# Separate gather buffer for the first block, and the second hidden layer deferred by one block, with the first block peeled out of the TensorE and VectorE loops

A Trainium2 kernel in raw Bass, reviewed for correctness before it was run.

## The reference

~~~python
import numpy as np
import jax
import jax.numpy as jnp
def _softmax(x, axis=-1):
    return jax.nn.softmax(x, axis=axis)
def _gelu(x):
    return jax.nn.gelu(x, approximate=True)
def _silu(x):
    return jax.nn.silu(x)
def _sigmoid(x):
    return jax.nn.sigmoid(x)
def _layernorm(x, axis=-1, eps=1e-05):
    m = jnp.mean(x, axis=axis, keepdims=True)
    v = jnp.var(x, axis=axis, keepdims=True)
    return (x - m) / jnp.sqrt(v + eps)
def _scatter_add(tgt, idx, src, axis=0):
    return tgt.at[idx].add(src)
def _segment_sum(src, seg, n):
    return jax.ops.segment_sum(src, seg, n)
kernel_name = 'mk_dlrm_tower_d1_rec_r8_3512b1'
def setup_inputs(seed: int=0):
    np.random.seed(seed)
    _w = jnp.asarray
    def _rec_inputs():
        import jax
        import jax.numpy as jnp
        _tk = jax.random.key(seed)
        ids = jnp.stack([jax.random.randint(jax.random.fold_in(_tk, 200 + f), (512,), 0, v, jnp.int32) for f, v in enumerate([125000, 1250, 1000, 12500, 12500, 1250, 1000, 1000, 1000, 1250, 1000, 1000, 1250, 1250, 1000, 1250, 12500, 12500, 1000, 1000, 12500, 1250, 1250, 1000, 1250, 1000])], axis=1)
        tbl_0 = 0.05 * jax.random.normal(jax.random.fold_in(_tk, 500 + 0), (125000, 128), jnp.float32)
        tbl_1 = 0.05 * jax.random.normal(jax.random.fold_in(_tk, 500 + 1), (1250, 128), jnp.float32)
        tbl_2 = 0.05 * jax.random.normal(jax.random.fold_in(_tk, 500 + 2), (1000, 128), jnp.float32)
        tbl_3 = 0.05 * jax.random.normal(jax.random.fold_in(_tk, 500 + 3), (12500, 128), jnp.float32)
        tbl_4 = 0.05 * jax.random.normal(jax.random.fold_in(_tk, 500 + 4), (12500, 128), jnp.float32)
        tbl_5 = 0.05 * jax.random.normal(jax.random.fold_in(_tk, 500 + 5), (1250, 128), jnp.float32)
        tbl_6 = 0.05 * jax.random.normal(jax.random.fold_in(_tk, 500 + 6), (1000, 128), jnp.float32)
        tbl_7 = 0.05 * jax.random.normal(jax.random.fold_in(_tk, 500 + 7), (1000, 128), jnp.float32)
        tbl_8 = 0.05 * jax.random.normal(jax.random.fold_in(_tk, 500 + 8), (1000, 128), jnp.float32)
        tbl_9 = 0.05 * jax.random.normal(jax.random.fold_in(_tk, 500 + 9), (1250, 128), jnp.float32)
        tbl_10 = 0.05 * jax.random.normal(jax.random.fold_in(_tk, 500 + 10), (1000, 128), jnp.float32)
        tbl_11 = 0.05 * jax.random.normal(jax.random.fold_in(_tk, 500 + 11), (1000, 128), jnp.float32)
        tbl_12 = 0.05 * jax.random.normal(jax.random.fold_in(_tk, 500 + 12), (1250, 128), jnp.float32)
        tbl_13 = 0.05 * jax.random.normal(jax.random.fold_in(_tk, 500 + 13), (1250, 128), jnp.float32)
        tbl_14 = 0.05 * jax.random.normal(jax.random.fold_in(_tk, 500 + 14), (1000, 128), jnp.float32)
        tbl_15 = 0.05 * jax.random.normal(jax.random.fold_in(_tk, 500 + 15), (1250, 128), jnp.float32)
        tbl_16 = 0.05 * jax.random.normal(jax.random.fold_in(_tk, 500 + 16), (12500, 128), jnp.float32)
        tbl_17 = 0.05 * jax.random.normal(jax.random.fold_in(_tk, 500 + 17), (12500, 128), jnp.float32)
        tbl_18 = 0.05 * jax.random.normal(jax.random.fold_in(_tk, 500 + 18), (1000, 128), jnp.float32)
        tbl_19 = 0.05 * jax.random.normal(jax.random.fold_in(_tk, 500 + 19), (1000, 128), jnp.float32)
        tbl_20 = 0.05 * jax.random.normal(jax.random.fold_in(_tk, 500 + 20), (12500, 128), jnp.float32)
        tbl_21 = 0.05 * jax.random.normal(jax.random.fold_in(_tk, 500 + 21), (1250, 128), jnp.float32)
        tbl_22 = 0.05 * jax.random.normal(jax.random.fold_in(_tk, 500 + 22), (1250, 128), jnp.float32)
        tbl_23 = 0.05 * jax.random.normal(jax.random.fold_in(_tk, 500 + 23), (1000, 128), jnp.float32)
        tbl_24 = 0.05 * jax.random.normal(jax.random.fold_in(_tk, 500 + 24), (1250, 128), jnp.float32)
        tbl_25 = 0.05 * jax.random.normal(jax.random.fold_in(_tk, 500 + 25), (1000, 128), jnp.float32)
        _rk = jax.random.fold_in(_tk, 7)
        r_dense_features = -0.000292821 + 1.00034 * jax.random.normal(jax.random.fold_in(_rk, 101), (512, 128), jnp.float32)
        W_top1 = 0.0405887 * jax.random.normal(jax.random.fold_in(_tk, 801), (607, 512), jnp.float32)
        W_top2 = 0.0441942 * jax.random.normal(jax.random.fold_in(_tk, 802), (512, 256), jnp.float32)
        W_top3 = 0.0625 * jax.random.normal(jax.random.fold_in(_tk, 803), (256, 1), jnp.float32)
        b_top1 = jnp.zeros((512,), jnp.float32)
        b_top2 = jnp.zeros((256,), jnp.float32)
        return (r_dense_features, ids, tbl_0, tbl_1, tbl_2, tbl_3, tbl_4, tbl_5, tbl_6, tbl_7, tbl_8, tbl_9, tbl_10, tbl_11, tbl_12, tbl_13, tbl_14, tbl_15, tbl_16, tbl_17, tbl_18, tbl_19, tbl_20, tbl_21, tbl_22, tbl_23, tbl_24, tbl_25, W_top1, b_top1, W_top2, b_top2, W_top3)
    r_dense_features, ids, tbl_0, tbl_1, tbl_2, tbl_3, tbl_4, tbl_5, tbl_6, tbl_7, tbl_8, tbl_9, tbl_10, tbl_11, tbl_12, tbl_13, tbl_14, tbl_15, tbl_16, tbl_17, tbl_18, tbl_19, tbl_20, tbl_21, tbl_22, tbl_23, tbl_24, tbl_25, W_top1, b_top1, W_top2, b_top2, W_top3 = _rec_inputs()
    def _L0_rec_setup():
        import jax, jax.numpy as jnp
        import numpy as np
        F = 26
        _TRIU_I, _TRIU_J = np.triu_indices(F + 1, k=1)
        key = jax.random.key(seed)
        k1, k2 = jax.random.split(key)
        B, D = (4096, 128)
        dense_features = jax.random.normal(k1, (B, D), dtype=jnp.float32)
        sparse_features = jax.random.normal(k2, (B, F, D), dtype=jnp.float32)
        return {'dense_features': dense_features, 'sparse_features': sparse_features}
    _L0_rec_all = _L0_rec_setup()
    _L0_rec_in = {k: v for k, v in _L0_rec_all.items() if k in ()}
    del _L0_rec_all
    return {'r_dense_features': r_dense_features, 'ids': ids, 'tbl_0': tbl_0, 'tbl_1': tbl_1, 'tbl_2': tbl_2, 'tbl_3': tbl_3, 'tbl_4': tbl_4, 'tbl_5': tbl_5, 'tbl_6': tbl_6, 'tbl_7': tbl_7, 'tbl_8': tbl_8, 'tbl_9': tbl_9, 'tbl_10': tbl_10, 'tbl_11': tbl_11, 'tbl_12': tbl_12, 'tbl_13': tbl_13, 'tbl_14': tbl_14, 'tbl_15': tbl_15, 'tbl_16': tbl_16, 'tbl_17': tbl_17, 'tbl_18': tbl_18, 'tbl_19': tbl_19, 'tbl_20': tbl_20, 'tbl_21': tbl_21, 'tbl_22': tbl_22, 'tbl_23': tbl_23, 'tbl_24': tbl_24, 'tbl_25': tbl_25, 'W_top1': W_top1, 'b_top1': b_top1, 'W_top2': W_top2, 'b_top2': b_top2, 'W_top3': W_top3}
def reference(r_dense_features, ids, tbl_0, tbl_1, tbl_2, tbl_3, tbl_4, tbl_5, tbl_6, tbl_7, tbl_8, tbl_9, tbl_10, tbl_11, tbl_12, tbl_13, tbl_14, tbl_15, tbl_16, tbl_17, tbl_18, tbl_19, tbl_20, tbl_21, tbl_22, tbl_23, tbl_24, tbl_25, W_top1, b_top1, W_top2, b_top2, W_top3):
    import jax
    import jax.numpy as jnp
    def _L0_rec_ref(dense_features, sparse_features):
        import jax, jax.numpy as jnp
        import numpy as np
        F = 26
        _TRIU_I, _TRIU_J = np.triu_indices(F + 1, k=1)
        combined = jnp.concatenate([dense_features[:, None, :], sparse_features], axis=1)
        interactions = jnp.einsum('bfd,bgd->bfg', combined, combined)
        interactions_flat = interactions[:, _TRIU_I, _TRIU_J]
        return jnp.concatenate([dense_features, interactions_flat], axis=1)
    e = jnp.stack([tbl_0[ids[:, 0]], tbl_1[ids[:, 1]], tbl_2[ids[:, 2]], tbl_3[ids[:, 3]], tbl_4[ids[:, 4]], tbl_5[ids[:, 5]], tbl_6[ids[:, 6]], tbl_7[ids[:, 7]], tbl_8[ids[:, 8]], tbl_9[ids[:, 9]], tbl_10[ids[:, 10]], tbl_11[ids[:, 11]], tbl_12[ids[:, 12]], tbl_13[ids[:, 13]], tbl_14[ids[:, 14]], tbl_15[ids[:, 15]], tbl_16[ids[:, 16]], tbl_17[ids[:, 17]], tbl_18[ids[:, 18]], tbl_19[ids[:, 19]], tbl_20[ids[:, 20]], tbl_21[ids[:, 21]], tbl_22[ids[:, 22]], tbl_23[ids[:, 23]], tbl_24[ids[:, 24]], tbl_25[ids[:, 25]]], axis=1)
    z = _L0_rec_ref(r_dense_features, e)
    z = z.reshape(z.shape[0], -1)
    h = jnp.concatenate([z, r_dense_features], axis=1)
    h = jnp.maximum(h @ W_top1 + b_top1, 0.0)
    h = jnp.maximum(h @ W_top2 + b_top2, 0.0)
    y = h @ W_top3
    return y
_drawn_inputs = setup_inputs
def setup_inputs(seed=0):
    import zlib
    import numpy as np
    out = dict(_drawn_inputs(seed))
    spreads = {'b_top1': (0.0, 0.1), 'b_top2': (0.0, 0.1)}
    factors = {}
    for name, (base, spread) in spreads.items():
        noise = np.random.default_rng([zlib.crc32(name.encode()), seed]).standard_normal(out[name].shape)
        drawn = base * np.exp(spread * noise) if base else spread * noise
        out[name] = jnp.asarray(drawn.astype(out[name].dtype))
    for name, factor in factors.items():
        out[name] = (out[name] * factor).astype(out[name].dtype)
    return out
~~~

## The kernel before

This version passed the check below.

~~~python
from contextlib import ExitStack
import concourse.bass as bass
from concourse import mybir
F32 = mybir.dt.float32
F32R = mybir.dt.float32r
I32 = mybir.dt.int32
ALU = mybir.AluOpType
ACT = mybir.ActivationFunctionType
P = 128
D = 128
BATCH = 512
BLOCKS = BATCH // P
LAST = BLOCKS - 1
TABLES = 26
SLOTS = TABLES + 1
PAD = 32
REPEATED = PAD - SLOTS
Q = 4
QUADRANTS = (
    (22, slice(6, 13, 2), slice(21, 25)),
    (13, slice(23, 27), slice(17, 21)),
    (22, slice(5, 12, 2), slice(23, 30, 2)),
    (13, slice(22, 32, 3), slice(13, 17)),
)
CHUNKS = 4
HID1, HID2 = 512, 256
NC1 = HID1 // P
SELECTED = (2, 6, 7, 8, 10, 11, 14)
GATHERED = tuple(t for t in range(TABLES) if t not in SELECTED)
SEL = len(SELECTED)
EARLY = SEL + 1
SEL_ROWS = 1024
KSEL = SEL_ROWS // P
HALF = KSEL // 2
FIRST_QUARTER_AT = SEL - 3
WARM_UP = 5
K_DVE = [KSEL - 1 - i % 2 for i in range(SEL)]
NG = len(GATHERED)
QUARTERS = 4
QS = P // QUARTERS
PER_TILE = QS // Q
TILES = QUARTERS
PER_DMA = P // QS
REST = NG % PER_DMA
def pair_places():
    slot = [*range(SLOTS), *range(REPEATED)]
    places = {}
    for q, (head, *columns) in enumerate(QUADRANTS):
        heads, tails = [range(PAD)[c] for c in columns]
        for k in range(CHUNKS):
            for row in range(PAD):
                f, g = sorted((slot[row], slot[(heads if row < head else tails)[k]]))
                if f != g:
                    places.setdefault((f, g), (PAD * q + row, k))
    assert len(places) == SLOTS * (SLOTS - 1) // 2
    return places
def gather_plan():
    whole = NG - REST
    plan = []
    for quarter in range(QUARTERS):
        s = quarter * QS
        gathers = []
        if quarter == 0 and REST % 2:
            gathers.append((NG - 1, 1, s, P))
        if quarter % 2 == 0 and REST >= 2:
            gathers.append((whole, 2, s, 2 * QS))
        gathers += [(t, PER_DMA, s, QS) for t in range(0, whole, PER_DMA)]
        first = (len(gathers) + 1) // 2
        plan += [gathers[:first], gathers[first:]]
    return plan
def merged(gathers):
    out = []
    for m, (t, n, s, ns) in enumerate(gathers):
        if out and out[-1][3:] == (n, s, ns) and out[-1][2] + n * out[-1][1] == t:
            out[-1] = (out[-1][0], out[-1][1] + 1, *out[-1][2:])
        else:
            out.append((m, 1, t, n, s, ns))
    return out
PLAN = gather_plan()
NGRP = len(PLAN)
assert NGRP == 2 * QUARTERS and max(map(len, PLAN)) <= 4
HALF_GRPS = QUARTERS
GATHERS = sum(len(group) for group in PLAN)
FIRST_GATHER = [sum(len(group) for group in PLAN[:i]) for i in range(NGRP)]
def build(nc, numbers_d, sel_ids_d, ident_d, dense_t_d, sel_tbl_d, tables_d,
          w1_pairs_d, w1_dense_d, b1_d, w2_d, b2_d, w3_d, y_d):
    ctx = ExitStack()
    with ctx:
        def sb(name, shape, dt=F32):
            return ctx.enter_context(nc.sbuf_tensor(name, shape, dt))
        def ps(name, shape):
            return ctx.enter_context(nc.psum_tensor(name, shape, F32))
        def sem(name):
            return ctx.enter_context(nc.semaphore(name))
        numbers = sb("numbers", [P, 2 * BLOCKS * GATHERS + KSEL], I32)
        ids = numbers[:, 0:BLOCKS * GATHERS]
        base = numbers[:, BLOCKS * GATHERS:2 * BLOCKS * GATHERS]
        row_number = numbers[:, 2 * BLOCKS * GATHERS:]
        idx = sb("idx", [P, BLOCKS * GATHERS], I32)
        sel_ids = sb("sel_ids", [P, SEL, BATCH], I32)
        row_id = sb("row_id", [P, KSEL])
        ident = sb("ident", [P, P])
        sel_tbl = [sb(f"sel_tbl{i}", [P, KSEL, D]) for i in range(SEL)]
        tbl_hi = [sb(f"tbl_hi{i}", [P, KSEL, D], F32R) for i in range(2)]
        tbl_lo = [sb(f"tbl_lo{i}", [P, KSEL, D], F32R) for i in range(2)]
        onehot = [sb(f"onehot{i}", [P, KSEL, BATCH], F32R) for i in range(2)]
        early = sb("early", [P, EARLY, BATCH])
        rows = sb("rows", [P, GATHERS, D])
        feat_t = sb("feat_t", [P, P, PAD])
        pairs = sb("pairs", [P, CHUNKS, P])
        w1_pairs = sb("w1_pairs", [P, CHUNKS, HID1])
        w1_dense2 = sb("w1_dense2", [P, 2, HID1])
        w1_dense = sb("w1_dense", [P, HID1])
        b1 = sb("b1", [P, NC1])
        w2 = sb("w2", [P, NC1, HID2])
        b2 = sb("b2", [P, HID2])
        w3 = sb("w3", [P, HID2])
        hid1_t = sb("hid1_t", [P, NC1, P])
        hid2 = sb("hid2", [P, HID2])
        hid2_w3 = sb("hid2_w3", [P, HID2])
        ones = sb("ones", [P, HID2])
        distance = sb("distance", [P, BATCH])
        y = sb("y", [P, BLOCKS])
        ps_tr = [ps(f"ps_tr{i}", [P, 4, P]) for i in range(2)]
        ps_gram = [ps(f"ps_gram{i}", [P, 2, 512]) for i in range(2)]
        ps_l1 = [ps(f"ps_l1{i}", [P, 2, 256]) for i in range(2)]
        sel_bank = [i % 4 for i in range(SEL - 1)] + [3]
        ps_sel = [ps_gram[bank // 2][:, bank % 2, :] for bank in sel_bank]
        ps_l2_last = ps_tr[0][:, 0:2, :]
        ps_l2 = ps_gram[1][:, 0, 0:HID2]
        numbers_in = sem("numbers_in")
        idx_ready = sem("idx_ready")
        row_id_set = sem("row_id_set")
        sel_ids_in = [sem(f"sel_ids_in{i}") for i in range(SEL)]
        first_half_in = sem("first_half_in")
        first_half_hi = sem("first_half_hi")
        sel_tbl_in = [sem(f"sel_tbl_in{i}") for i in range(SEL)]
        ident_in = sem("ident_in")
        dense_in = sem("dense_in")
        w1_dense_in = sem("w1_dense_in")
        w1_in = sem("w1_in")
        w2_in = sem("w2_in")
        b1_in = sem("b1_in")
        w3_in = sem("w3_in")
        rows_in = [sem(f"rows_in{i}") for i in range(NGRP)]
        repeats_feat = sem("repeats_feat")
        ones_set = sem("ones_set")
        tails_dve = sem("tails_dve")
        tails_act = sem("tails_act")
        hid2_biased = sem("hid2_biased")
        distance_done = sem("distance_done")
        w1_dense_sum = sem("w1_dense_sum")
        hi_done = sem("hi_done")
        lo_done = sem("lo_done")
        onehot_dve = sem("onehot_dve")
        onehot_act = sem("onehot_act")
        sel_done = sem("sel_done")
        early_psum = sem("early_psum")
        early_feat = sem("early_feat")
        last_early_feat = sem("last_early_feat")
        tr_done = sem("tr_done")
        feat_dve = sem("feat_dve")
        feat_act = sem("feat_act")
        half_gram_done = sem("half_gram_done")
        gram_done = sem("gram_done")
        pairs_dve = sem("pairs_dve")
        pairs_act = sem("pairs_act")
        l1_done = sem("l1_done")
        hid1_act = sem("hid1_act")
        hid1_dve = sem("hid1_dve")
        l2_done = sem("l2_done")
        y_done = sem("y_done")
        out_done = sem("out_done")
        block = ctx.enter_context(nc.Block())
        def pairs_out(engine, copy, tile, quads, tails_sem, tails_count, halves=slice(0, 2)):
            src = ps_gram[tile % 2][:, halves, :].rearrange("p h (n j g) -> p h n j g", j=Q, g=PAD)
            dst = pairs[:, :, tile * QS:(tile + 1) * QS].rearrange("p k (h n j) -> p h n j k", h=2, j=Q)[:, halves]
            for q, (_, _, tails) in enumerate(QUADRANTS):
                for j in quads:
                    last = copy(dst[PAD * q:PAD * (q + 1), :, :, j, :],
                                src[PAD * j:PAD * (j + 1), :, :, j, tails])
            last.then_inc(tails_sem, 1)
            engine.wait_ge(tails_sem, tails_count)
            for q, (head, heads, _) in enumerate(QUADRANTS):
                for j in quads:
                    last = copy(dst[PAD * q:PAD * q + head, :, :, j, :],
                                src[PAD * j:PAD * j + head, :, :, j, heads])
            return last
        @block.sync
        def _(sp):
            sp.dma_start(numbers[:], numbers_d).then_inc(numbers_in, 16)
            for i in range(SEL):
                if i == FIRST_QUARTER_AT:
                    sp.dma_start(ident[:], ident_d).then_inc(ident_in, 16)
                sp.dma_start(sel_ids[:, i, :], sel_ids_d[i, :].partition_broadcast(P)).then_inc(sel_ids_in[i], 16)
                if i == 0:
                    sp.dma_start(sel_tbl[i][:, 0:HALF], sel_tbl_d[i][:, 0:HALF]).then_inc(first_half_in, 16)
                    sp.dma_start(sel_tbl[i][:, HALF:KSEL], sel_tbl_d[i][:, HALF:KSEL]).then_inc(sel_tbl_in[i], 16)
                else:
                    sp.dma_start(sel_tbl[i][:], sel_tbl_d[i]).then_inc(sel_tbl_in[i], 16)
            sp.dma_start(early[:, 0, :], dense_t_d).then_inc(dense_in, 16)
            sp.dma_start(w1_dense2[:], w1_dense_d).then_inc(w1_dense_in, 16)
            sp.dma_start(w1_pairs[:], w1_pairs_d).then_inc(w1_in, 16)
            sp.dma_start(b1[:], b1_d).then_inc(b1_in, 16)
            sp.dma_start(w2[:], w2_d).then_inc(w2_in, 16)
            sp.dma_start(b2[:], b2_d.partition_broadcast(P)).then_inc(w3_in, 16)
            sp.dma_start(w3[:], w3_d.partition_broadcast(P)).then_inc(w3_in, 16)
            sp.wait_ge(y_done, BLOCKS)
            sp.dma_start(y_d, y[:]).then_inc(out_done, 16)
            sp.wait_ge(out_done, 16)
        def feat_out(copy, i):
            for m, count, t0, n, s0, ns in merged(PLAN[i]):
                g = EARLY + t0
                last = copy(feat_t[:, s0:s0 + ns, g:g + n * count].rearrange("d s f -> d f s"),
                            ps_tr[i % 2][:, m:m + count, :].rearrange("d m (f s) -> d (m f) s", f=n))
            return last
        @block.gpsimd
        def _(pool):
            pool.wait_ge(numbers_in, 16)
            nc.gpsimd.tensor_tensor(idx[:], ids, base, ALU.add).then_inc(idx_ready, 1)
            pool.wait_ge(idx_ready, 1)
            for c in range(BLOCKS):
                for i, gathers in enumerate(PLAN):
                    if c >= 1:
                        pool.wait_ge(tr_done, (c - 1) * NGRP + i + 1)
                    for n in range(FIRST_GATHER[i], FIRST_GATHER[i] + len(gathers)):
                        col = c * GATHERS + n
                        pool.indirect_dma_start(
                            out=rows[:, n, :], out_offset=None, in_=tables_d,
                            in_offset=bass.IndirectOffsetOnAxis(ap=idx[:, col:col + 1], axis=0),
                        ).then_inc(rows_in[i], 16)
        @block.tensor
        def _(pe):
            def transposes(c, i):
                quarter = i // 2
                pe.wait_ge(rows_in[i], (c + 1) * (16 * len(PLAN[i])))
                if not (isinstance(c, int) and c * HALF_GRPS + quarter == 0):
                    pe.wait_ge(feat_act if i % 2 else feat_dve, c * HALF_GRPS + quarter)
                for m in range(len(PLAN[i])):
                    last = nc.tensor.transpose(ps_tr[i % 2][:, m, :], rows[:, FIRST_GATHER[i] + m, :], ident[:])
                last.then_inc(tr_done, 1)
            def quarter_transposes(c, quarter):
                transposes(c, 2 * quarter)
                transposes(c, 2 * quarter + 1)
            def gram(c, tile, half_too=False):
                pe.wait_ge(feat_dve, c * HALF_GRPS + (tile + 1))
                pe.wait_ge(feat_act, c * HALF_GRPS + (tile + 1))
                if tile == 0:
                    pe.wait_ge(early_feat, c + 1)
                    pe.wait_ge(repeats_feat, c + 1)
                    pe.wait_ge(last_early_feat, c + 1)
                if tile >= 2:
                    pe.wait_ge(pairs_dve, c * TILES + (tile - 1))
                    pe.wait_ge(pairs_act, c * TILES + (tile - 1))
                for n in range(PER_TILE):
                    s = tile * QS + n * Q
                    half, m = divmod(n, PER_TILE // 2)
                    last = nc.tensor.matmul(
                        ps_gram[tile % 2][:, half, m * P:(m + 1) * P],
                        feat_t[:, s:s + Q, :].rearrange("d s f -> d (s f)"),
                        feat_t[:, s:s + Q, :].rearrange("d s f -> d (s f)"), start=True, stop=True)
                    if half_too and n == PER_TILE // 2 - 1:
                        last.then_inc(half_gram_done, 1)
                last.then_inc(gram_done, 1)
            def hidden1_dense(c):
                for h in range(NC1):
                    nc.tensor.matmul(ps_l1[h // 2][:, h % 2, 0:P], w1_dense[:, h * P:(h + 1) * P],
                                     early[:, 0, bass.ts(c, P)], start=(h % 2 == 0), stop=False,
                                     skip_group_check=True)
            def hidden1_pairs(c):
                pe.wait_ge(pairs_dve, (c + 1) * TILES)
                pe.wait_ge(pairs_act, (c + 1) * TILES)
                for h in range(NC1):
                    for k in range(CHUNKS):
                        last = nc.tensor.matmul(ps_l1[h // 2][:, h % 2, 0:P], w1_pairs[:, k, h * P:(h + 1) * P],
                                                pairs[:, k, :], start=False, stop=(k == CHUNKS - 1),
                                                skip_group_check=True)
                    if h % 2 == 1:
                        last.then_inc(l1_done, 1)
            def hidden2(c):
                for h in range(NC1):
                    if h == 0:
                        pe.wait_ge(hid1_act, c + 1)
                    if h == 2:
                        pe.wait_ge(hid1_dve, c + 1)
                    last = nc.tensor.matmul(ps_l2, hid1_t[:, h, :], w2[:, h, :], start=(h == 0), stop=(h == NC1 - 1))
                last.then_inc(l2_done, 1)
            def last_hidden2_bias():
                nc.tensor.matmul(ps_l2_last, ones[0:1, 0:P], b2[0:1, :], start=True, stop=False)
            def last_hidden2():
                pe.wait_ge(hid1_act, BLOCKS)
                for h in range(NC1):
                    if h == 2:
                        pe.wait_ge(hid1_dve, BLOCKS)
                    last = nc.tensor.matmul(ps_l2_last, hid1_t[:, h, :], w2[:, h, :], start=False, stop=(h == NC1 - 1))
                last.then_inc(l2_done, 1)
            pe.wait_ge(ones_set, 1)
            for _ in range(WARM_UP):
                nc.tensor.matmul(ps_tr[1][:, 0:2, :], ones[:, 0:P], ones[:], start=True, stop=True)
            for i in range(SEL):
                if i == FIRST_QUARTER_AT:
                    pe.wait_ge(ident_in, 16)
                    quarter_transposes(0, 0)
                if i == 0:
                    pe.wait_ge(first_half_hi, 1)
                else:
                    pe.wait_ge(hi_done, i + 1)
                if sel_bank[i] in sel_bank[:i]:
                    pe.wait_ge(sel_done, i - sel_bank[:i][::-1].index(sel_bank[i]))
                for k in range(KSEL):
                    if i == 0 and k == HALF:
                        pe.wait_ge(hi_done, 1)
                    if k < K_DVE[i]:
                        pe.wait_ge(onehot_dve, sum(K_DVE[:i]) + k + 1)
                    else:
                        pe.wait_ge(onehot_act, i * KSEL + k - sum(K_DVE[:i + 1]) + 1)
                    nc.tensor.matmul(ps_sel[i], tbl_hi[i % 2][:, k, :], onehot[i % 2][:, k, :],
                                     start=(k == 0), stop=False)
                if i == SEL - 1:
                    quarter_transposes(0, 1)
                pe.wait_ge(lo_done, i + 1)
                for k in range(KSEL):
                    last = nc.tensor.matmul(ps_sel[i], tbl_lo[i % 2][:, k, :], onehot[i % 2][:, k, :],
                                            start=False, stop=(k == KSEL - 1))
                last.then_inc(early_psum, 1)
            gram(0, 0)
            pe.wait_ge(sel_done, SEL)
            pe.wait_ge(dense_in, 16)
            pe.wait_ge(w1_dense_sum, 1)
            pe.wait_ge(w1_in, 16)
            pe.wait_ge(w2_in, 16)
            pe.wait_ge(w3_in, 32)
            with pe.Fori(0, BLOCKS - 1) as c:
                quarter_transposes(c, 2)
                gram(c, 1)
                quarter_transposes(c, 3)
                gram(c, 2)
                gram(c, 3)
                hidden1_dense(c)
                quarter_transposes(c + 1, 0)
                hidden1_pairs(c)
                quarter_transposes(c + 1, 1)
                hidden2(c)
                gram(c + 1, 0)
            c = BLOCKS - 1
            quarter_transposes(c, 2)
            gram(c, 1)
            gram(c, 2)
            quarter_transposes(c, 3)
            gram(c, 3, half_too=True)
            hidden1_dense(c)
            last_hidden2_bias()
            hidden1_pairs(c)
            last_hidden2()
        @block.scalar
        def _(act):
            def repeated_slots(c):
                nc.scalar.copy(feat_t[:, :, SLOTS:PAD].rearrange("d s f -> d f s"),
                               early[:, 0:REPEATED, bass.ts(c, P)]).then_inc(repeats_feat, 1)
            def early_slots(c):
                nc.scalar.copy(feat_t[:, :, 0:SEL].rearrange("d s f -> d f s"),
                               early[:, 0:SEL, bass.ts(c, P)]).then_inc(early_feat, 1)
            def last_selected_slot(source):
                nc.scalar.copy(feat_t[:, :, SEL], source).then_inc(last_early_feat, 1)
            def gathered_slots(c, quarter):
                for i in (2 * quarter, 2 * quarter + 1):
                    if i % 2 == 1:
                        act.wait_ge(tr_done, c * NGRP + (i + 1))
                        feat_out(nc.scalar.copy, i).then_inc(feat_act, 1)
            def interactions(c, tile):
                act.wait_ge(gram_done, c * TILES + (tile + 1))
                pairs_out(act, nc.scalar.copy, tile, (0, 1), tails_act, c * TILES + (tile + 1)).then_inc(pairs_act, 1)
            def last_interactions():
                tile, count = TILES - 1, BLOCKS * TILES
                act.wait_ge(half_gram_done, 1)
                pairs_out(act, nc.scalar.copy, tile, (0, 1), tails_act, count, slice(0, 1))
                act.wait_ge(gram_done, count)
                pairs_out(act, nc.scalar.copy, tile, (0, 1), tails_act, count + 1, slice(1, 2)).then_inc(pairs_act, 1)
            def second_half(c):
                gathered_slots(c, 2)
                interactions(c, 1)
                gathered_slots(c, 3)
                interactions(c, 2)
                if isinstance(c, int):
                    last_interactions()
                else:
                    interactions(c, 3)
            def hidden1(c):
                act.wait_ge(l1_done, c * 2 + 1)
                for h in range(2):
                    last = nc.scalar.activation(hid1_t[:, h, :], ps_l1[0][:, h, 0:P], ACT.Relu, bias=b1[:, h:h + 1])
                last.then_inc(hid1_act, 1)
            for i in range(SEL):
                if i == FIRST_QUARTER_AT + 2:
                    gathered_slots(0, 0)
                if i == 0:
                    act.wait_ge(first_half_in, 16)
                    nc.scalar.copy(tbl_hi[i][:, 0:HALF], sel_tbl[i][:, 0:HALF]).then_inc(first_half_hi, 1)
                    act.wait_ge(sel_tbl_in[i], 16)
                    nc.scalar.copy(tbl_hi[i][:, HALF:KSEL], sel_tbl[i][:, HALF:KSEL]).then_inc(hi_done, 1)
                else:
                    act.wait_ge(sel_tbl_in[i], 16)
                    if i >= 2:
                        act.wait_ge(early_psum, i - 1)
                    nc.scalar.copy(tbl_hi[i % 2][:], sel_tbl[i][:]).then_inc(hi_done, 1)
                act.wait_ge(row_id_set, 1)
                act.wait_ge(sel_ids_in[i], 16)
                for k in range(K_DVE[i], KSEL):
                    n = i * KSEL + k - sum(K_DVE[:i + 1])
                    if n >= 1:
                        act.wait_ge(onehot_act, n)
                    nc.scalar.activation(distance[:], sel_ids[:, i, :], ACT.Abs, bias=row_id[:, k:k + 1],
                                         scale=-1.0).then_inc(distance_done, 1)
                    act.wait_ge(distance_done, n + 1)
                    nc.scalar.activation(onehot[i % 2][:, k, :], distance[:], ACT.Relu, bias=1.0,
                                         scale=-1.0).then_inc(onehot_act, 1)
                if i >= 1:
                    act.wait_ge(early_psum, i)
                    nc.scalar.copy(early[:, i, :], ps_sel[i - 1]).then_inc(sel_done, 1)
            act.wait_ge(dense_in, 16)
            act.wait_ge(sel_done, REPEATED - 1)
            repeated_slots(0)
            act.wait_ge(sel_done, SEL - 1)
            act.wait_ge(dense_in, 16)
            early_slots(0)
            act.wait_ge(early_psum, SEL)
            last_selected_slot(ps_sel[SEL - 1][:, 0:P])
            nc.scalar.copy(early[:, SEL, :], ps_sel[SEL - 1]).then_inc(sel_done, 1)
            act.wait_ge(sel_done, SEL)
            act.wait_ge(b1_in, 16)
            gathered_slots(0, 1)
            interactions(0, 0)
            with act.Fori(0, BLOCKS - 1) as c:
                second_half(c)
                repeated_slots(c + 1)
                early_slots(c + 1)
                last_selected_slot(early[:, SEL, bass.ts(c + 1, P)])
                gathered_slots(c + 1, 0)
                hidden1(c)
                gathered_slots(c + 1, 1)
                interactions(c + 1, 0)
            second_half(LAST)
            hidden1(BLOCKS - 1)
        @block.vector
        def _(dve):
            def gathered_slots(c, quarter):
                for i in (2 * quarter, 2 * quarter + 1):
                    if i % 2 == 0:
                        dve.wait_ge(tr_done, c * NGRP + (i + 1))
                        feat_out(nc.vector.tensor_copy, i).then_inc(feat_dve, 1)
            nc.vector.memset(ones[:], 1.0).then_inc(ones_set, 1)
            dve.wait_ge(numbers_in, 16)
            nc.vector.tensor_copy(row_id[:], row_number).then_inc(row_id_set, 1)
            dve.wait_ge(row_id_set, 1)
            for i in range(SEL):
                if i == FIRST_QUARTER_AT + 2:
                    gathered_slots(0, 0)
                dve.wait_ge(sel_ids_in[i], 16)
                if i >= 2:
                    dve.wait_ge(early_psum, i - 1)
                for k in range(K_DVE[i]):
                    nc.vector.tensor_scalar(onehot[i % 2][:, k, :], sel_ids[:, i, :], row_id[:, k:k + 1],
                                            None, ALU.is_equal).then_inc(onehot_dve, 1)
                dve.wait_ge(hi_done, i + 1)
                nc.vector.tensor_tensor(tbl_lo[i % 2][:], sel_tbl[i][:], tbl_hi[i % 2][:].bitcast(F32),
                                        ALU.subtract).then_inc(lo_done, 1)
            def interactions(c, tile):
                dve.wait_ge(gram_done, c * TILES + (tile + 1))
                pairs_out(dve, nc.vector.tensor_copy, tile, (2, 3), tails_dve, c * TILES + (tile + 1)).then_inc(pairs_dve, 1)
            def last_interactions():
                tile, count = TILES - 1, BLOCKS * TILES
                dve.wait_ge(half_gram_done, 1)
                pairs_out(dve, nc.vector.tensor_copy, tile, (2, 3), tails_dve, count, slice(0, 1))
                dve.wait_ge(gram_done, count)
                pairs_out(dve, nc.vector.tensor_copy, tile, (2, 3), tails_dve, count + 1, slice(1, 2)).then_inc(pairs_dve, 1)
            def second_half(c):
                gathered_slots(c, 2)
                interactions(c, 1)
                gathered_slots(c, 3)
                interactions(c, 2)
                if isinstance(c, int):
                    last_interactions()
                else:
                    interactions(c, 3)
            def hidden1(c):
                dve.wait_ge(l1_done, c * 2 + 2)
                for h in range(2, 4):
                    last = nc.vector.tensor_scalar(hid1_t[:, h, :], ps_l1[1][:, h % 2, 0:P], b1[:, h:h + 1], 0.0,
                                                   ALU.add, ALU.max)
                last.then_inc(hid1_dve, 1)
            def output(c):
                dve.wait_ge(l2_done, c + 1)
                nc.vector.tensor_tensor(hid2[:], ps_l2, b2[:], ALU.add).then_inc(hid2_biased, 1)
                dve.wait_ge(hid2_biased, c + 1)
                nc.vector.scalar_tensor_tensor(out=hid2_w3[:], in0=hid2[:], scalar=0.0, in1=w3[:], op0=ALU.max,
                                               op1=ALU.mult, accum_out=y[:, bass.ts(c, 1)]).then_inc(y_done, 1)
            gathered_slots(0, 1)
            dve.wait_ge(w1_dense_in, 16)
            nc.vector.tensor_tensor(w1_dense[:], w1_dense2[:, 0, :], w1_dense2[:, 1, :],
                                    ALU.add).then_inc(w1_dense_sum, 1)
            dve.wait_ge(b1_in, 16)
            dve.wait_ge(w3_in, 32)
            interactions(0, 0)
            with dve.Fori(0, BLOCKS - 1) as c:
                second_half(c)
                gathered_slots(c + 1, 0)
                hidden1(c)
                output(c)
                gathered_slots(c + 1, 1)
                interactions(c + 1, 0)
            second_half(LAST)
            hidden1(BLOCKS - 1)
            dve.wait_ge(l2_done, BLOCKS)
            nc.vector.scalar_tensor_tensor(out=hid2_w3[:].rearrange("s (a b) -> s a b", a=2), in0=ps_l2_last,
                                           scalar=0.0, in1=w3[:].rearrange("s (a b) -> s a b", a=2), op0=ALU.max,
                                           op1=ALU.mult, accum_out=y[:, LAST:BLOCKS]).then_inc(y_done, 1)
def kernel(**inputs):
    import numpy as np
    import concourse.bacc as bacc
    from concourse.bass_utils import run_bass_kernel_spmd
    nc = bacc.Bacc("TRN2", target_bir_lowering=False, num_devices=1)
    arrays = {}
    def give(name, a):
        name = "in_" + name
        arrays[name] = np.ascontiguousarray(a)
        return nc.dram_tensor(name, arrays[name].shape, mybir.dt.from_np(arrays[name].dtype),
                              kind="ExternalInput").ap()
    ids = np.asarray(inputs["ids"])
    dense = np.asarray(inputs["r_dense_features"])
    w1 = np.asarray(inputs["W_top1"])
    slot_feature = [0] + [1 + t for t in SELECTED] + [1 + t for t in GATHERED]
    tri_i, tri_j = np.triu_indices(SLOTS, k=1)
    pair_row = {(int(i), int(j)): D + n for n, (i, j) in enumerate(zip(tri_i, tri_j))}
    w1_pairs = np.zeros((P, CHUNKS, HID1), w1.dtype)
    for (f, g), (row, chunk) in pair_places().items():
        i, j = sorted((slot_feature[f], slot_feature[g]))
        w1_pairs[row, chunk] = w1[pair_row[i, j]]
    sel_tbl = np.zeros((SEL, SEL_ROWS, D), np.float32)
    for n, t in enumerate(SELECTED):
        sel_tbl[n, :inputs[f"tbl_{t}"].shape[0]] = np.asarray(inputs[f"tbl_{t}"])
    tbl_rows = [inputs[f"tbl_{t}"].shape[0] for t in GATHERED]
    first_row = np.concatenate([[0], np.cumsum(tbl_rows)[:-1]]).astype(np.int32)
    ids_cols, base_cols = [], []
    for c in range(BLOCKS):
        for gathers in PLAN:
            for t0, n, s0, ns in gathers:
                samples = slice(c * P + s0, c * P + s0 + ns)
                ids_cols.append(np.concatenate([ids[samples, GATHERED[t]] for t in range(t0, t0 + n)]))
                base_cols.append(np.repeat(first_row[t0:t0 + n], ns))
    row_number = np.arange(SEL_ROWS, dtype=np.int32).reshape(P, KSEL)
    args = [
        give("numbers", np.concatenate([np.stack(ids_cols, axis=1), np.stack(base_cols, axis=1), row_number], axis=1)),
        give("sel_ids", ids[:, list(SELECTED)].T),
        give("ident", np.eye(P, dtype=np.float32)),
        give("dense_t", dense.T),
        give("sel_tbl", sel_tbl.reshape(SEL, P, KSEL, D)),
        give("tables", np.concatenate([np.asarray(inputs[f"tbl_{t}"]) for t in GATHERED])),
        give("w1_pairs", w1_pairs),
        give("w1_dense", np.stack([w1[:D], w1[-D:]], axis=1)),
        give("b1", np.asarray(inputs["b_top1"]).reshape(NC1, P).T),
        give("w2", np.asarray(inputs["W_top2"]).reshape(NC1, P, HID2).transpose(1, 0, 2)),
        give("b2", np.asarray(inputs["b_top2"])),
        give("w3", np.asarray(inputs["W_top3"]).reshape(HID2)),
    ]
    y = nc.dram_tensor("out_y", (P, BLOCKS), F32, kind="ExternalOutput").ap()
    build(nc, *args, y)
    result = run_bass_kernel_spmd(nc, [arrays], core_ids=[0])
    return np.asarray(result.results[0]["out_y"]).T.reshape(BATCH, 1)
~~~

## The change

Block 0 gathers into its own `first_rows` tile with its own semaphores, so GPSIMD can issue block 1's gathers into `rows` without waiting for block 0's transposes. The second-layer matmuls of block c-1 move into block c, so TensorE no longer waits for the ReLU evacuation right after the first layer. Block 0 is peeled from the TensorE and VectorE loops, and the loops then run c = 1 and 2. The deferred result goes to a free half of `ps_gram[0]`, or of `ps_gram[1]` for the block before last.

~~~diff
--- before.py
+++ after.py
@@ -104,8 +104,9 @@
         tbl_hi = [sb(f"tbl_hi{i}", [P, KSEL, D], F32R) for i in range(2)]
         tbl_lo = [sb(f"tbl_lo{i}", [P, KSEL, D], F32R) for i in range(2)]
         onehot = [sb(f"onehot{i}", [P, KSEL, BATCH], F32R) for i in range(2)]
         early = sb("early", [P, EARLY, BATCH])
+        first_rows = sb("first_rows", [P, GATHERS, D])
         rows = sb("rows", [P, GATHERS, D])
         feat_t = sb("feat_t", [P, P, PAD])
         pairs = sb("pairs", [P, CHUNKS, P])
         w1_pairs = sb("w1_pairs", [P, CHUNKS, HID1])
@@ -126,9 +127,10 @@
         ps_l1 = [ps(f"ps_l1{i}", [P, 2, 256]) for i in range(2)]
         sel_bank = [i % 4 for i in range(SEL - 1)] + [3]
         ps_sel = [ps_gram[bank // 2][:, bank % 2, :] for bank in sel_bank]
         ps_l2_last = ps_tr[0][:, 0:2, :]
-        ps_l2 = ps_gram[1][:, 0, 0:HID2]
+        ps_l2 = ps_gram[0][:, 0, 0:HID2]
+        ps_l2_before_last = ps_gram[1][:, 0, 0:HID2]
         numbers_in = sem("numbers_in")
         idx_ready = sem("idx_ready")
         row_id_set = sem("row_id_set")
         sel_ids_in = [sem(f"sel_ids_in{i}") for i in range(SEL)]
@@ -141,8 +143,9 @@
         w1_in = sem("w1_in")
         w2_in = sem("w2_in")
         b1_in = sem("b1_in")
         w3_in = sem("w3_in")
+        first_rows_in = [sem(f"first_rows_in{i}") for i in range(NGRP)]
         rows_in = [sem(f"rows_in{i}") for i in range(NGRP)]
         repeats_feat = sem("repeats_feat")
         ones_set = sem("ones_set")
         tails_dve = sem("tails_dve")
@@ -220,25 +223,30 @@
             nc.gpsimd.tensor_tensor(idx[:], ids, base, ALU.add).then_inc(idx_ready, 1)
             pool.wait_ge(idx_ready, 1)
             for c in range(BLOCKS):
                 for i, gathers in enumerate(PLAN):
-                    if c >= 1:
+                    if c >= 2:
                         pool.wait_ge(tr_done, (c - 1) * NGRP + i + 1)
                     for n in range(FIRST_GATHER[i], FIRST_GATHER[i] + len(gathers)):
                         col = c * GATHERS + n
                         pool.indirect_dma_start(
-                            out=rows[:, n, :], out_offset=None, in_=tables_d,
+                            out=(rows if c else first_rows)[:, n, :], out_offset=None, in_=tables_d,
                             in_offset=bass.IndirectOffsetOnAxis(ap=idx[:, col:col + 1], axis=0),
-                        ).then_inc(rows_in[i], 16)
+                        ).then_inc((rows_in if c else first_rows_in)[i], 16)
         @block.tensor
         def _(pe):
             def transposes(c, i):
                 quarter = i // 2
-                pe.wait_ge(rows_in[i], (c + 1) * (16 * len(PLAN[i])))
-                if not (isinstance(c, int) and c * HALF_GRPS + quarter == 0):
+                first = isinstance(c, int) and c == 0
+                if first:
+                    pe.wait_ge(first_rows_in[i], 16 * len(PLAN[i]))
+                else:
+                    pe.wait_ge(rows_in[i], c * (16 * len(PLAN[i])))
+                if not (first and quarter == 0):
                     pe.wait_ge(feat_act if i % 2 else feat_dve, c * HALF_GRPS + quarter)
+                source = first_rows if first else rows
                 for m in range(len(PLAN[i])):
-                    last = nc.tensor.transpose(ps_tr[i % 2][:, m, :], rows[:, FIRST_GATHER[i] + m, :], ident[:])
+                    last = nc.tensor.transpose(ps_tr[i % 2][:, m, :], source[:, FIRST_GATHER[i] + m, :], ident[:])
                 last.then_inc(tr_done, 1)
             def quarter_transposes(c, quarter):
                 transposes(c, 2 * quarter)
                 transposes(c, 2 * quarter + 1)
@@ -276,15 +284,14 @@
                                                 pairs[:, k, :], start=False, stop=(k == CHUNKS - 1),
                                                 skip_group_check=True)
                     if h % 2 == 1:
                         last.then_inc(l1_done, 1)
-            def hidden2(c):
+            def hidden2(c, out):
+                pe.wait_ge(hid1_act, c + 1)
                 for h in range(NC1):
-                    if h == 0:
-                        pe.wait_ge(hid1_act, c + 1)
                     if h == 2:
                         pe.wait_ge(hid1_dve, c + 1)
-                    last = nc.tensor.matmul(ps_l2, hid1_t[:, h, :], w2[:, h, :], start=(h == 0), stop=(h == NC1 - 1))
+                    last = nc.tensor.matmul(out, hid1_t[:, h, :], w2[:, h, :], start=(h == 0), stop=(h == NC1 - 1))
                 last.then_inc(l2_done, 1)
             def last_hidden2_bias():
                 nc.tensor.matmul(ps_l2_last, ones[0:1, 0:P], b2[0:1, :], start=True, stop=False)
             def last_hidden2():
@@ -329,22 +336,34 @@
             pe.wait_ge(w1_dense_sum, 1)
             pe.wait_ge(w1_in, 16)
             pe.wait_ge(w2_in, 16)
             pe.wait_ge(w3_in, 32)
-            with pe.Fori(0, BLOCKS - 1) as c:
+            def second_half(c):
                 quarter_transposes(c, 2)
                 gram(c, 1)
                 quarter_transposes(c, 3)
                 gram(c, 2)
                 gram(c, 3)
                 hidden1_dense(c)
                 quarter_transposes(c + 1, 0)
+            def hidden1_and_next_tile(c):
                 hidden1_pairs(c)
                 quarter_transposes(c + 1, 1)
-                hidden2(c)
+            second_half(0)
+            hidden1_and_next_tile(0)
+            gram(1, 0)
+            with pe.Fori(1, LAST) as c:
+                second_half(c)
+                pe.wait_ge(pairs_dve, c * TILES + 3)
+                pe.wait_ge(pairs_act, c * TILES + 3)
+                hidden2(c - 1, ps_l2)
+                hidden1_and_next_tile(c)
+                pe.wait_ge(hid2_biased, c)
                 gram(c + 1, 0)
-            c = BLOCKS - 1
+            c = LAST
+            hidden2(c - 1, ps_l2_before_last)
             quarter_transposes(c, 2)
+            pe.wait_ge(hid2_biased, c)
             gram(c, 1)
             gram(c, 2)
             quarter_transposes(c, 3)
             gram(c, 3, half_too=True)
@@ -487,9 +506,9 @@
                 for h in range(2, 4):
                     last = nc.vector.tensor_scalar(hid1_t[:, h, :], ps_l1[1][:, h % 2, 0:P], b1[:, h:h + 1], 0.0,
                                                    ALU.add, ALU.max)
                 last.then_inc(hid1_dve, 1)
-            def output(c):
+            def output(c, ps_l2):
                 dve.wait_ge(l2_done, c + 1)
                 nc.vector.tensor_tensor(hid2[:], ps_l2, b2[:], ALU.add).then_inc(hid2_biased, 1)
                 dve.wait_ge(hid2_biased, c + 1)
                 nc.vector.scalar_tensor_tensor(out=hid2_w3[:], in0=hid2[:], scalar=0.0, in1=w3[:], op0=ALU.max,
@@ -500,15 +519,22 @@
                                     ALU.add).then_inc(w1_dense_sum, 1)
             dve.wait_ge(b1_in, 16)
             dve.wait_ge(w3_in, 32)
             interactions(0, 0)
-            with dve.Fori(0, BLOCKS - 1) as c:
+            def next_tile(c):
+                gathered_slots(c + 1, 1)
+                interactions(c + 1, 0)
+            second_half(0)
+            gathered_slots(1, 0)
+            hidden1(0)
+            next_tile(0)
+            with dve.Fori(1, LAST) as c:
                 second_half(c)
                 gathered_slots(c + 1, 0)
+                output(c - 1, ps_l2)
                 hidden1(c)
-                output(c)
-                gathered_slots(c + 1, 1)
-                interactions(c + 1, 0)
+                next_tile(c)
+            output(LAST - 1, ps_l2_before_last)
             second_half(LAST)
             hidden1(BLOCKS - 1)
             dve.wait_ge(l2_done, BLOCKS)
             nc.vector.scalar_tensor_tensor(out=hid2_w3[:].rearrange("s (a b) -> s a b", a=2), in0=ps_l2_last,
~~~

## The check

The check is the build for the chip, then a run in the instruction-level simulator with its race detector on. The run must end, and the outputs must be finite and agree with the reference within bounds. The ways it can end:

A. it passes
B. a data race: two accesses to the same memory (SBUF, PSUM or DRAM) that nothing orders, a PSUM bank conflict among them
C. a semaphore race: a wait that different increments can meet, or an increment or clear that is not ordered with a wait and can change what the wait sees
D. deadlock or hang: instructions wait on each other for ever, whether the build finds the cycle, the simulator stops, or the run times out
E. NaN or inf turns up in an output or on the way
F. wrong values: finite, but they differ from the reference by more than the check allows
G. a read of memory that was never written or still holds another tile's data, or an access out of bounds
H. the build refuses the kernel: no space, an operand or instruction that the hardware rules do not allow, or a check of the builder such as low-precision accumulation
I. the chip stops the program with an error

## The review, before the run

**Gather buffers.** Block 0 writes `first_rows` and block 1 writes `rows`, which nothing used earlier, so dropping the wait for c = 1 is sound. For c = 2 and 3, `tr_done >= (c-1)*8+i+1` says that group i of the previous block has been transposed. TensorE waits `first_rows_in[i] >= 16*len` for block 0 and `rows_in[i] >= c*16*len` afterwards. These totals match the increments, and block c+1 cannot add to `rows_in[i]` before block c's wait has passed. Safe.

**Space.** The SBUF tiles come to about 176 KB per partition with the extra 9,728 bytes. PSUM still uses exactly 8 banks. Safe.

**`ps_l2` in `ps_gram[0]`.** `hidden2(c - 1, ps_l2)` follows waits for `pairs_dve` and `pairs_act` at `c*TILES+3`, so tile 2 has been copied out. `gram(c + 1, 0)` reuses the bank only after `hid2_biased >= c`, which `output(c - 1)` supplies. Safe.

**`ps_l2_before_last` in `ps_gram[1]`.** Tile 3 of block 2 was drained before `hidden1_pairs(2)`. `gram(3, 1)` comes after `hid2_biased >= 3`. Safe.

**`ps_l1` and `hid1_t`.** In the loop, `hidden1_dense(c)` now runs before `hidden2(c-1)`. However, `gram(c, 2)` has waited for `pairs_*` at `4c+1`, and both engines issue those increments after `hidden1(c-1)`. `hid1_t` is rewritten only after `l1_done` of block c, which follows `hidden2(c-1)` on TensorE. Safe.

**`l2_done` count.** Blocks 0 and 1 in the loop, block 2 after it and the last block make four increments. `output` waits for 1, 2 and 3, and the tail waits for 4. Safe.

**VectorE's peeled block.** This deserves the least trust. `second_half` on VectorE is untouched and still ends with:

`if isinstance(c, int): last_interactions()`
`else: interactions(c, 3)`

In the old code the only integer argument was `LAST`, so the type test meant "last block". The new code calls `second_half(0)` with a Python integer, so block 0 takes the `last_interactions()` branch. TensorE's new `transposes` tests `c == 0` explicitly, but this function has no such test.

`last_interactions()` first does `dve.wait_ge(half_gram_done, 1)`. Only `gram(c, 3, half_too=True)` increments that semaphore, and TensorE reaches it in block 3.

Counting block 0:
- VectorE finishes tiles 0, 1 and 2, so `pairs_dve` = 3 and `feat_dve` = 4. It then stops at `half_gram_done >= 1` with the value 0.
- TensorE completes `gram(0, 3)`, since `pairs_dve >= 2` holds. It then runs `hidden1_dense(0)` and `quarter_transposes(1, 0)`, where `feat_dve >= 4` holds. In `hidden1_pairs(0)` it waits for `pairs_dve >= 4`, and the value stays 3.
- ScalarE passes a loop register, so it takes `interactions(c, 3)` correctly. It goes on to `hidden1(0)` and waits for `l1_done >= 1`, which TensorE never gives.
- GPSIMD stops in block 2 once its next wait needs a transpose count beyond 10. SP waits for `y_done >= 4`.

VectorE waits for a TensorE instruction that lies behind TensorE's own wait for VectorE, so the cycle is closed. Even without it, block 0 would use the last block's `tails_dve` counts of 16 and 17.

**Races before the stop.** Up to that point the order is the old one, apart from the disjoint `first_rows` buffer. `transposes(1, 0)` still waits for `feat_dve >= 4` before it overwrites `ps_tr[0]`. No unordered pair was found.

**Numerics and shapes.** The arithmetic is unchanged. `bass.ts(c, 1)` receives c-1 in {0, 1} from the loop and then the integer 2, all within `y`'s four columns.

Chances: A 2%, B 2%, C 1%, D 92%, E 0.5%, F 0.5%, G 0.5%, H 1%, I 0.5%.

Forecast: D

## The result

The version deadlocked.

~~~text
DeadlockException: Deadlock detected!
simulate(): machine quiescent with 19 timeline(s) still parked — deadlock:
  core 0 I-1127: parked on SemWait { wait: SyncWait { sync_type: semaphore, id: 164, ant_name: Some("l1_done"), wait_mode: sem_ge_reg, wait_value: None, wait_reg: Some("Activation_tmp_1124") }, receive_overhead_ns: 8 }
  core 0 I-1128: parked on DeviceAcquire { device: Engine { engine: Activation, component: WAIT_STAGE }, role: OTHER, parts: DeviceParts { mask: 65535, mode: 0 } }
  core 0 I-1130: parked on DeviceAcquire { device: Engine { engine: Activation, component: WAIT_STAGE }, role: OTHER, parts: DeviceParts { mask: 65535, mode: 0 } }
  core 0 I-1384: parked on SemWait { wait: SyncWait { sync_type: semaphore, id: 160, ant_name: Some("half_gram_done"), wait_mode: sem_ge_imm, wait_value: Some(1), wait_reg: None }, receive_overhead_ns: 7 }
  core 0 I-1385: parked on DeviceAcquire { device: Engine { engine: DVE, component: WAIT_STAGE }, role: OTHER, parts: DeviceParts { mask: 65535, mode: 0 } }
  core 0 I-1386: parked on DeviceAcquire { device: Engine { engine: DVE, component: WAIT_STAGE }, role: OTHER, parts: DeviceParts { mask: 65535, mode: 0 } }
  core 0 I-1387: parked on DeviceAcquire { device: Engine { engine: DVE, component: WAIT_STAGE }, role: OTHER, parts: DeviceParts { mask: 65535, mode: 0 } }
  core 0 I-1388: parked on DeviceAcquire { device: Engine { engine: DVE, component: WAIT_STAGE }, role: OTHER, parts: DeviceParts { mask: 65535, mode: 0 } }
  core 0 I-1389: parked on DeviceAcquire { device: Engine { engine: DVE, component: WAIT_STAGE }, role: OTHER, parts: DeviceParts { mask: 65535, mode: 0 } }
  core 0 I-1390: parked on DeviceAcquire { device: Engine { engine: DVE, component: WAIT_STAGE }, role: OTHER, parts: DeviceParts { mask: 65535, mode: 0 } }
  core 0 I-1391: parked on DeviceAcquire { device: Engine { engine: DVE, component: WAIT_STAGE }, role: OTHER, parts: DeviceParts { mask: 65535, mode: 0 } }
  core 0 I-1393: parked on DeviceAcquire { device: Engine { engine: DVE, component: WAIT_STAGE }, role: OTHER, parts: DeviceParts { mask: 65535, mode: 0 } }
  core 0 I-1397: parked on DeviceAcquire { device: Engine { engine: DVE, component: ISSUE_QUEUE }, role: OTHER, parts: DeviceParts { mask: 65535, mode: 0 } }
  core 0 I-220: parked on SemWait { wait: SyncWait { sync_type: semaphore, id: 157, ant_name: Some("tr_done"), wait_mode: sem_ge_imm, wait_value: Some(11), wait_reg: None }, receive_overhead_ns: 8 }
  core 0 I-624: parked on SemWait { wait: SyncWait
~~~

## The repair

A later version passed the same check. Against the failing version:

~~~diff
--- before.py
+++ after.py
@@ -400,7 +400,7 @@
                 interactions(c, 1)
                 gathered_slots(c, 3)
                 interactions(c, 2)
-                if isinstance(c, int):
+                if isinstance(c, int) and c == LAST:
                     last_interactions()
                 else:
                     interactions(c, 3)
@@ -497,7 +497,7 @@
                 interactions(c, 1)
                 gathered_slots(c, 3)
                 interactions(c, 2)
-                if isinstance(c, int):
+                if isinstance(c, int) and c == LAST:
                     last_interactions()
                 else:
                     interactions(c, 3)
~~~

## Which parts matter

Each of these was run through the same check:

- only the part of the repair at lines 403 to 403 (from `if isinstance(c, int):`) of the failing version: deadlocked, as before
- only the part of the repair at lines 500 to 500 (from `if isinstance(c, int):`) of the failing version: passed the check

## Why

**The fault.** VectorE's `second_half` chooses its last step by type: `if isinstance(c, int): last_interactions()`. Before the change, the only integer passed to it was `LAST`, so the test meant "last block". The change peels block 0 out of the loop and calls `second_half(0)`, so block 0 also takes the `last_interactions()` branch.

That branch begins with `dve.wait_ge(half_gram_done, 1)`. The only increment is `last.then_inc(half_gram_done, 1)` under `half_too`, and the only call that sets it is `gram(c, 3, half_too=True)`, in TensorE's code for `LAST`.

**Code order.**
- TensorE: `second_half(0)` runs `gram(0, 3)` without `half_too`, then `hidden1_dense(0)` and `quarter_transposes(1, 0)`. Next comes `hidden1_pairs(0)`, whose first line is `pe.wait_ge(pairs_dve, (c + 1) * TILES)`, that is 4. The increment of `half_gram_done` comes only after the loop.
- VectorE: tiles 0, 1 and 2 raise `pairs_dve` to 3. Then comes the wait for `half_gram_done`, and only behind it the fourth `pairs_dve` increment.

So TensorE waits at `pairs_dve >= 4`, ahead of its increment of `half_gram_done`. VectorE waits for that increment, ahead of its own fourth `pairs_dve`. Neither can move.

**The message.**
- I-1384 waits on `half_gram_done` for 1, and the DVE wait stage is backed up behind it.
- I-1127 waits on `l1_done` through an Activation register. This is ScalarE's `hidden1(c)` in its loop, which counts to the first trip, since `hidden1_pairs(0)` has not run.
- I-220 waits for `tr_done` 11. That fits GPSIMD at c = 2, i = 2: (2-1)*8 + 2 + 1 = 11. VectorE's other wait for 11, in `gathered_slots(1, 1)`, lies behind the one where it is stuck.
- TensorE has given 8 transposes groups for block 0 and 2 for block 1, which is 10. A count below 11 also rules out that VectorE had reached `LAST`.

**The repair.** The edit at line 500, in VectorE's block, makes the test `isinstance(c, int) and c == LAST`. Block 0 then takes `interactions(0, 3)`. It waits for `gram_done >= 4`, which `gram(0, 3)` supplies, and raises `tails_dve` and `pairs_dve` to 4. This alone passed. It is a cure: block 0 gets a wait that its own trip can meet, and no check is loosened.

The edit at line 403 is the same one in ScalarE's block. It has nothing to do with the fault. ScalarE's loop was not peeled, so its `second_half` receives only the loop register and `LAST`, and the old and new tests agree. Alone, it deadlocked as before.

Supplying `half_gram_done` in block 0 instead would not be enough by the code (not run). `last_interactions()` uses `count = BLOCKS * TILES`, so `pairs_out` would then wait for `tails_dve` 16 with only 4 given.

Since line 500 alone passes, the new gather buffer, the deferred `hidden2` and the bank choices contribute nothing to the failure.

**Not settled.** The message is cut at I-624, so TensorE's wait on `pairs_dve` is derived from the code and not read from the tool. Which engine owns I-220 is inferred from its value. Whether the change saves time is not shown.

## On a chip

Yes. By the code, VectorE waits for an increment that TensorE issues only after a wait on VectorE, and nothing in that depends on the simulator. The Trainium skill, "Debugging Trainium Hangs", names unsatisfiable semaphore waits as a cause of kernel hangs, which end at the execution timeout; no chip run is shown.

## The review in hindsight

The review named the fault, the line and the right letter. The step that decided it was reading code the change had not touched: "In the old code the only integer argument was `LAST`, so the type test meant "last block"", followed by a search for whoever increments `half_gram_done`.

Its counts agree with the printed message. VectorE is parked on `half_gram_done`, ScalarE on `l1_done`, and a `tr_done` wait stands at 11, one past the 10 it computed. Its statement that ScalarE takes `interactions(c, 3)` correctly is borne out by the run of line 500 alone, which passed with ScalarE's test unedited.

The places it closed as safe (the gather buffers, the banks for the deferred layer, the semaphore totals) are consistent with the pass of the version with only line 500 changed. No real flaw was found.

## What to carry to other kernels

When a trip is peeled out of a hardware loop, look at every helper that it now calls with a Python integer, including helpers the change does not touch. A test such as `isinstance(c, int)` that stood for "last trip" also becomes true for the peeled first trip; test the trip itself as well, as `isinstance(c, int) and c == LAST` does here. For each wait the peeled trip reaches, find the increment and check that its issuer can get there without something behind the wait. Do this per engine: here the engine whose loop was not peeled needed no edit.
